# A change to a kernel

A Trainium2 kernel in raw Bass. Each change is traced through the code before it is run; then its result is given, and at the end why.

## The inputs

From the reference program:

~~~python
kernel_name = 'mk_macaron_d1_jaxref_r8_966d9e'
~~~

The reference program's inputs, by name, type and shape:

~~~text
L0_attn_hidden_states: float32 [16, 256, 128]
L0_attn_Wq: float32 [128, 128]
L0_attn_Wk: float32 [128, 128]
L0_attn_Wv: float32 [128, 128]
L0_attn_Wb: float32 [128, 4]
L0_attn_conv_q_w: float32 [128, 4]
L0_attn_conv_k_w: float32 [128, 4]
L0_attn_conv_v_w: float32 [128, 4]
L0_attn_ms_w3: float32 [128, 3]
L0_attn_ms_w15: float32 [128, 15]
L0_attn_ms_w31: float32 [128, 31]
L0_attn_kernel_mix_w: float32 [96, 32]
L0_attn_channel_mixer_w: float32 [128, 128]
L0_attn_fusion_w1: float32 [140, 256]
L0_attn_fusion_b1: float32 [256]
L0_attn_fusion_w2: float32 [256, 12]
L0_attn_fusion_b2: float32 [12]
L0_attn_o_norm_w: float32 [32]
L0_attn_Wo: float32 [128, 128]
L0_ffn_gate_w: float32 [8, 128]
L0_ffn_wi_gate: float32 [8, 512, 128]
L0_ffn_wi_up: float32 [8, 512, 128]
L0_ffn_wo: float32 [8, 128, 512]
~~~

## The kernel

This version passes the check below. Parts that the changes do not touch are left out, as marked.

~~~python
from contextlib import ExitStack
import numpy as np
import concourse.bass as bass
from concourse import mybir
F32 = mybir.dt.float32
F32R = mybir.dt.float32r
BF16 = mybir.dt.bfloat16
U32 = mybir.dt.uint32
ALU = mybir.AluOpType
ACT = mybir.ActivationFunctionType
AX = mybir.AxisListType
P = 128
BATCH, SEQ, D = 16, 256, 128
H, DH = 4, 32
CHUNK = 32
NT = BATCH * SEQ // P
# ... lines 17 to 19 left out
NCH = SEQ // CHUNK
QC = P // CHUNK
E, TOPK, F = 8, 2, 512
# ... lines 23 to 31 left out
ROWS = P // DH
# ... lines 33 to 36 left out
SEQS = GRP * P // SEQ
HALVES = 2
HCH = NCH // HALVES
NH = NCH * H
# ... lines 41 to 43 left out
NGRP = NT // GRP
NOUT = 3 * H
# ... lines 46 to 64 left out
def shape_constants():
# ... lines 66 to 68 left out
    c[:, C_HEAD:C_HEAD + H] = p[:, None] // DH == np.arange(H)[None, :]
# ... lines 70 to 97 left out
class Raw:
    def __init__(self, m):
# ... lines 100 to 108 left out
        self.mixs, self.ms31s = m.sb("mixs", [P, DH]), m.sb("ms31s", [P, ROWS])
        self.part = m.sb("part", [P, NEAR + 3, D])
        self.wb = m.sb("wb_raw", [P, H])
        self.w1s, self.w1t = (m.sb(f"w1{n}_raw", [STACK, 2 * D]) for n in "st")
        self.w1t_hi = m.sb("w1t_hi", [STACK, 2 * D], F32R)
    def loads(self, io, k):
# ... lines 115 to 121 left out
        ] + [(self.w1s[CHUNK * i:CHUNK * i + NOUT, :], io.w1[D:D + NOUT, :]) for i in range(2)] \
          + [(self.w1t[2 * CHUNK:2 * CHUNK + NOUT, :], io.w1[D:D + NOUT, :])] \
          + [(self.onorm[DH * h:DH * h + DH, :], io.onorm.rearrange("(d a) -> d a", a=1)) for h in range(H)]
    def mix_loads(self, io):
        return [(self.mixT[DH * h:DH * h + DH, 3 * DH * h:3 * DH * h + 3 * DH], io.mixT) for h in range(H)]
# ... lines 127 to 138 left out
    def split_taps(self, pool, k, folded):
        pool.tensor_copy(k.wb_hi[:].rearrange("p (h c) -> p h c", h=H), bc(self.wb[:].unsqueeze(2), [P, H, DH]))
# ... lines 141 to 146 left out
    def split_gates(self, pool, k, stacked):
        pool.tensor_tensor(k.w1_lo[:], self.w1[:], k.w1_hi[:], ALU.subtract)
        pool.tensor_tensor(k.wb_lo[:].rearrange("p (h c) -> p h c", h=H), bc(self.wb[:].unsqueeze(2), [P, H, DH]),
                           k.wb_hi[:].rearrange("p (h c) -> p h c", h=H), ALU.subtract)
# ... lines 151 to 154 left out
    def fold_apart(self, pool, k):
        w31 = lambda lag: self.ms31[:, LAGS - 1 - lag:LAGS - lag]
        head = lambda h: slice(h * DH, h * DH + DH)
# ... lines 158 to 165 left out
    def fold_near(self, pool, k):
        w31 = lambda lag: self.ms31[:, LAGS - 1 - lag:LAGS - lag]
        for n in range(NEAR):
            pool.tensor_scalar(self.full[:, 2 + n, 0:D - DH], self.base[:, 2, DH:D], w31(n), None, ALU.mult)
    def fold_parts(self, pool, k, folded):
        for n in range(NEAR):
            pool.tensor_scalar(self.part[:, n, DH:D], self.base[:, 1, DH:D], self.ms15[:, NEAR - 1 - n:NEAR - n], None,
                               ALU.mult)
        for n in range(3):
            last = pool.tensor_scalar(self.part[:, NEAR + n, DH:D], self.base[:, 0, DH:D], self.ms3[:, 2 - n:3 - n], None,
# ... lines 176 to 178 left out
    def sum_lags(self, pool, k, folded):
        near = self.full[:, 2:PASSES, 0:D - DH]
        for n in range(0, NEAR, 3):
            last = pool.tensor_tensor(near[:, n:n + 3, :], near[:, n:n + 3, :], self.part[:, n:n + 3, DH:D], ALU.add)
        last.then_inc(folded, 1)
        pool.wait_ge(folded, 4)
        pool.tensor_tensor(near[:, 0:3, :], near[:, 0:3, :], self.part[:, NEAR:, DH:D], ALU.add).then_inc(folded, 1)
# ... lines 186 to 236 left out
def route(nc, io, keep, raw):
    k = keep
    with ExitStack() as ctx:
# ... lines 240 to 253 left out
        gap, ratio, share = sb("gap", [P, NT]), sb("ratio", [P, NT]), sb("share", [P, NT, TOPK])
# ... lines 255 to 265 left out
        sgot, later = sem("sgot"), sem("later")
# ... lines 267 to 281 left out
        def _(sp):
# ... lines 283 to 295 left out
            load_expert(sp, io, k.w, 0, later)
# ... lines 297 to 299 left out
            for dst, src in loads:
                sp.dma_start(dst, src).then_inc(later, 16)
            sp.dma_start(io.rows[SLOTS:SLOTS + 1, :], zero[0:1, 0:D]).then_inc(later, 16)
            sp.dma_start(io.wide[0:1, :], zero[0:1, 0:WIDE]).then_inc(later, 16)
# ... lines 304 to 306 left out
            clear(sp, io.token, later)
            keep_rows(2)
            keep_rows(3)
            sp.wait_ge(later, 16 * (len(loads) + 5))
        @block.vector
        def _(dve):
# ... lines 313 to 415 left out
            link(dve.reciprocal(share[:, :, 0], gap[:]))
            link(dve.tensor_tensor(share[:, :, 1], share[:, :, 0], ratio[:], ALU.mult))
            dve.scalar_tensor_tensor(k.share[:], share[:], 0.5, valid[:], ALU.mult, ALU.mult)
# ... lines 419 to 450 left out
        def _(pe):
# ... lines 452 to 512 left out
            pe.wait_ge(mgot, 16 * H)
# ... lines 514 to 539 left out
def experts(nc, io, keep, name, raw=None, spent=None):
    k = keep
    with ExitStack() as ctx:
# ... lines 543 to 556 left out
        pt, po = m.ps(f"{name}_pt", [P, 2, 512]), m.ps(f"{name}_po", [P, 2, 512])
# ... lines 558 to 601 left out
        def down_bank(tile):
            return po[:, tile % 2, 0:P]
# ... lines 604 to 651 left out
        def _(pe):
            def turn(q, part):
                if q >= E:
                    pe.wait_ge(xgot[q % NX], rows_got(q))
                elif q:
# ... lines 657 to 690 left out
            for q in range(NQ):
                pe.wait_ge(wsplit, 2 * q + 2)
                for n in range(NB):
# ... lines 694 to 703 left out
                    elif q and q < LAST and n in DOWN_AT:
# ... lines 705 to 733 left out
        def _(dve):
# ... lines 735 to 738 left out
            def low_rows(q, half):
                par = q % 2
                cols = slice(FIRST_PART, CAP) if half else slice(0, FIRST_PART)
                dve.wait_ge(evac, 2 * q + half + 1)
                if half and q // E in BY_TOKEN:
                    index(q)
                dve.tensor_tensor(xlo[par][:, cols], pt[:, half, 0:cols.stop - cols.start], xhi[par][:, cols],
                                  ALU.subtract).then_inc(xsplit, 1)
            def evacuate(tile):
# ... lines 748 to 755 left out
                elif q < E:
# ... lines 757 to 772 left out
            low_rows(0, 0)
            for q in range(NQ):
                for n in range(NB):
# ... lines 776 to 782 left out
                    elif q and q < LAST and n in EVAC_AT:
                        evacuate(CT * (q - 1) + EVAC_AT.index(n))
                    if not q and n == REST_AT:
                        low_rows(0, 1)
                    if q + 1 < NQ and n in ROWS_AT(q):
                        low_rows(q + 1, ROWS_AT(q).index(n))
# ... lines 789 to 862 left out
        part = prod[:, 0:shape[1] * shape[2]].rearrange("p (i c) -> p i c", i=shape[1])
# ... lines 864 to 867 left out
def attention(nc, io, keep, spent):
    k = keep
    UNITS, TURNS, TERMS = 6, 8, 3
    QUARTERS, QN = 4, NCH // 4
# ... lines 872 to 875 left out
    strip = lambda i: slice(i * CHUNK, i * CHUNK + CHUNK)
    with ExitStack() as ctx:
# ... lines 878 to 884 left out
        kq = sb("kq", [P, 3, NCH, SEQS, CHUNK])
# ... lines 886 to 888 left out
        kn = [sb(f"kn{i}", [P, NCH, SEQS, DH]) for i in range(2)]
        vh = sb("vh", [P, NCH, SEQS, DH])
        v = sb("v", [P, NCH, D])
        root = sb("root", [P, NCH, H])
        rn = [sb(f"rn{i}", [P, NCH, H]) for i in range(2)]
# ... lines 894 to 896 left out
        solve_u = low[:].rearrange("p a b -> p (a b)").rearrange("p (g i) -> p g i", i=CHUNK)
        solve_w = nmat
        loc = [sb(f"loc{i}", [P, NH, CHUNK]) for i in range(2)]
        u, wT = sb("u", [P, NCH, SEQS, DH]), sb("wT", [P, NCH, SEQS, CHUNK])
        state = sb("state", [P, SEQS * DH])
# ... lines 902 to 912 left out
        lg = [sb(f"lg{i}", [P, HCH * H, 3]) for i in range(2)]
        top, oss, ors = sb("ltop", [P, HCH * H]), sb("oss", [P, HCH * H]), sb("ors", [P, HCH * H])
# ... lines 915 to 925 left out
        gap, ratio, share = sb("gap", [P, GRP]), sb("ratio", [P, GRP]), sb("share", [P, GRP, TOPK])
        offset, base, lane, found = sb("offset", [P, GRP]), sb("base", [P, GRP]), sb("lane", [P, GRP]), sb("found", [P, NL])
        free = [t.bitcast(BF16) for t in (inv[:].rearrange("p a b -> p (a b)"), kn[0][:].rearrange("p n s d -> p (n s d)"),
# ... lines 929 to 933 left out
        pp = m.ps("a_pp", [P, 3, 512])
        po = m.ps("a_po", [P, 2, 512])
        pc = m.ps("a_pc", [P, 512])
        pread, pstate, plist = pc[:, 0:P], pc[:, P:2 * P], po[:, 1, 0:2 * NL]
        oback = (pp[:, 1, :], pp[:, 2, :])
        mixback = (pp[:, 1, :], pc[:])
# ... lines 940 to 950 left out
        grammed, masked, prepared, weighted = sem("grammed"), sem("masked"), sem("prepared"), sem("weighted")
        usolved, ukept, wsolved, wkept = sem("usolved"), sem("ukept"), sem("wsolved"), sem("wkept")
# ... lines 953 to 970 left out
        def _(sp):
# ... lines 972 to 988 left out
            for a in range(NGRP):
# ... lines 990 to 995 left out
                for half in range(HALVES):
                    behind(sp, zdone, 6 * a + 3 * half - 1)
                    for done, part, stack in ((vhigh, vhi, shi), (vlow, vlo, slo)):
                        sp.wait_ge(done, 2 * a + 2)
                        for r in range(ROWS):
                            at = LAGS - 1 - NEAR - r + half * P
                            sp.dma_start(stack[r * DH:r * DH + DH, :, :].bitcast(F32),
                                         part[0:DH, :, at:at + P].bitcast(F32)).then_inc(shifted, 16)
# ... lines 1004 to 1066 left out
        def _(pe):
# ... lines 1068 to 1082 left out
            def keys(a, at, count):
                for i in range(at, min(at + count, KEYS)):
                    if i < 24:
                        b, step = divmod(i, 12)
                        if step == 0:
                            pe.wait_ge(xhigh, 2 * a + b + 1)
                            pe.wait_ge(xlow, 2 * a + b + 1)
                        convolve(a, 1, b, step)
                    elif i < 30:
                        b, step = divmod(i - 24, TERMS)
                        if step == 0:
                            pe.wait_ge(silued, UNITS * a + 1 + b)
                        x, w = ((xhi, k.wb_hi), (xlo, k.wb_hi), (xhi, k.wb_lo))[step]
                        mm = pe.matmul(pz[:, b, :].rearrange("p (s l) -> p s l", s=2), w[:],
                                       x[a % 2][:, 2 * b:2 * b + 2, PAD:PAD + SEQ], start=(step == 0), stop=(step == 2))
                        if step == 2:
                            mm.then_inc(bprojected, 1)
                    else:
                        b, step = divmod(i - 30, 12)
                        if step == 0:
                            pe.wait_ge(tanhed, 2 * a + 1 + b)
                        convolve(a, 0, b, step)
                return min(at + count, KEYS)
            def values(a, at, count):
                for i in range(at, min(at + count, VALUES)):
# ... lines 1108 to 1111 left out
                    elif step == 0:
# ... lines 1113 to 1115 left out
            def scales(q, at, count):
                a, half = divmod(q, 2)
                for i in range(at, min(at + count, SCALES)):
# ... lines 1119 to 1127 left out
                    elif first and half and a + 1 < NGRP:
                        pe.wait_ge(silued, UNITS * (a + 1) + 3 + bank)
                    elif first and half:
                        pe.wait_ge(zkept, 6 * a + 3 - bank)
                    elif first:
                        pe.wait_ge(silued, UNITS * a + 6 - bank)
                        pe.wait_ge(vlow, 2 * a + 2)
                    if kind == Z_STACKED:
                        x, w = ((shi, k.lag_hi), (slo, k.lag_hi), (shi, k.lag_lo))[term]
                        start = 0
                    else:
                        x, w = ((vhi, k.lag_hi), (vlo, k.lag_hi), (vhi, k.lag_lo))[term]
                        start = LAGS - 1 - lag + half * P
                    mm = pe.matmul(pz[:, bank, :].rearrange("p (s l) -> p s l", s=SEQS), w[:, kind + lag, :],
                                   x[:, :, start:start + P], start=first, stop=last)
                    if last:
                        mm.then_inc(zdone, 1)
                return min(at + count, SCALES)
            def lengths(a, b):
                pe.wait_ge(squared, 2 * a + b + 1)
                if not b:
                    behind(pe, mskept, 2 * a - 1)
                for n in range(NCH):
                    mm = pe.matmul(pp[64 * b:64 * b + 64, 1, n * H:n * H + H],
                                   sq[:, n, :, :].rearrange("p s c -> p (s c)"),
                                   k.const[:, C_HEAD:C_HEAD + H], start=True, stop=True)
                mm.then_inc(sumsq, 1)
            def chunks(ap, n):
                return ap[:, n, :, :].rearrange("p s c -> p (s c)")
            def turn_values(g, half):
                if half:
                    pe.wait_ge(vkept, 2 * g + 1)
                else:
                    behind(pe, posread, g)
# ... lines 1162 to 1212 stand in the diff
                pe.wait_ge(stated, 7 * g + n)
                if n == 1:
                    pe.wait_ge(wkept, 2 * g + 1)
                if n == HCH:
                    pe.wait_ge(wkept, 2 * g + 2)
                for s in range(SEQS):
                    for h in range(H):
                        mm = pe.matmul(pread[strip(h), strip(s)], wT[strip(h), n, s, :], state[strip(h), strip(s)],
                                       start=True, stop=True)
                mm.then_inc(reads, 1)
                for s in range(SEQS):
                    at = (n % HCH * SEQS + s) * DH
                    for h in range(H):
                        pe.matmul(po[strip(h), n // HCH, at:at + DH], kq[strip(h), g % 2 * 2, n, s, :],
                                  state[strip(h), strip(s)], start=(n == HCH and s == 0), stop=False,
                                  skip_group_check=True)
            def update(g, n):
                if n:
                    pe.wait_ge(subbed, 7 * g + n)
                else:
                    pe.wait_ge(ukept, 2 * g + 1)
                    behind(pe, okept, 2 * g)
                    behind(pe, crossed, 2 * g - 1)
                if n < NCH - 1:
                    for s in range(SEQS):
                        for h in range(H):
                            mm = pe.matmul(pstate[strip(h), strip(s)], kn[g % 2][strip(h), n, s, :],
                                           u[strip(h), n, s, :], start=True, stop=True)
                    mm.then_inc(updated, 1)
                for s in range(SEQS):
                    at = (n % HCH * SEQS + s) * DH
                    for h in range(H):
                        mm = pe.matmul(po[strip(h), n // HCH, at:at + DH], loc[g % 2][strip(h), n * SEQS + s, :],
                                       u[strip(h), n, s, :], start=(n == 0 and s == 0), stop=True,
                                       skip_group_check=True)
                mm.then_inc(outs, 1)
            def turn_outputs(q):
# ... lines 1250 to 1253 left out
                elif half:
                    pe.wait_ge(ukept, 2 * g + 2)
                elif g + 1 < NGRP:
# ... lines 1257 to 1262 left out
            def channels(q):
# ... lines 1264 to 1270 left out
                for i in range(HCH):
                    for n, part in enumerate(z):
                        mm = pe.matmul(pp[:, 1, i * P:i * P + P], chunks(part, half * HCH + i), k.chan[:, n, :],
                                       start=(n == 0), stop=(n == 2))
                mm.then_inc(chaned, 1)
            def turn_means(q):
# ... lines 1277 to 1281 left out
                for i in range(HCH):
                    mm = pe.transpose(pp[0:STACK, 1, i * P:i * P + P], mean[:, i, :], ident)
                mm.then_inc(meanturned, 1)
            def hide(q, f):
# ... lines 1286 to 1288 left out
                elif f and not half:
                    pe.wait_ge(mskept, q + 2)
                elif not half:
                    pe.wait_ge(vkept, 2 * g + 2)
                pe.wait_ge(meanlow, q + 1)
                bank = pp[:, f, :]
# ... lines 1295 to 1301 left out
            def logits(q):
                pe.wait_ge(gelued, 2 * q + 2)
                for i in range(HCH):
                    for f in range(2):
                        mm = pe.matmul(pp[:, 0, i * NOUT:i * NOUT + NOUT], chunks(hdn[:, f, :, :, :], i), k.w2[:, f, :],
# ... lines 1307 to 1316 left out
            def output(q):
# ... lines 1318 to 1322 left out
                for s in range(SEQS):
                    mm = pe.matmul(pp[:, 0, s * P:s * P + P], oT[:, s, :, :].rearrange("p n c -> p (n c)"), k.wout[:],
                                   start=True, stop=True)
                mm.then_inc(done, 1)
            def route_turn(r, half):
# ... lines 1328 to 1330 left out
                elif half:
# ... lines 1332 to 1334 left out
                bank = pz[:, 0, :] if r == NGRP - 1 and not half else pp[:, 0, :]
# ... lines 1336 to 1338 left out
            def route_score(r, first=0, last=GRP):
# ... lines 1340 to 1342 left out
                bank = po[:, 0, :] if r == NGRP - 1 else pp[:, 0, :]
# ... lines 1344 to 1346 left out
                if last == GRP:
                    mm.then_inc(scored, 1)
            def list_spots(r):
                pe.wait_ge(marked, r + 1)
                if not r:
                    pe.wait_ge(crossed, 2 * NGRP)
                for j in range(GRP):
                    at = r * GRP + j
                    mm = pe.matmul(plist, by_lane(r)[:, j, :], spots(r)[:, j, :, :].rearrange("p t a -> p (t a)"),
                                   start=(at == 0), stop=(at == NT - 1))
                mm.then_inc(listed, 1)
            def route_count(r):
                pe.wait_ge(counted, r + 1)
                pe.wait_ge(read_scores, r + 1)
                flat = hot[:].rearrange("p a b c -> p a (b c)")
                ppos = pp[:, 0, :]
                pe.matmul(ppos[:, 0:GRP * TOPK * E], k.upper[:], flat, start=True, stop=False)
                for j in range(GRP - 1):
                    pe.matmul(ppos[:, (j + 1) * TOPK * E:GRP * TOPK * E], k.ones[:],
                              bc(flat[:, j:j + 1, :], [P, GRP - 1 - j, TOPK * E]), start=False, stop=False)
                pe.matmul(ppos[:, 0:GRP * TOPK * E], k.ones[:], bc(seen[r % 2][:], [P, GRP, TOPK * E]),
                          start=False, stop=True).then_inc(placed, 1)
            def idle(g, count):
                if g == NGRP - 1:
                    keep_clock(pe, k, pz[:, 1, :], count)
            def stage(g):
# ... lines 1373 to 1400 stand in the diff
                        turn_values(g, f - 11)
                    if here and f == 11:
# ... lines 1403 to 1409 stand in the diff
                    if here:
                        read(g, n)
                    slot(2 * n)
                    if here:
                        update(g, n)
                    slot(2 * n + 1)
                assert not ahead or (at["keys"], at["values"]) == (KEYS, VALUES)
                assert not here or at["scales"] == SCALES
                part = 0
                filler = lambda count: scales(2 * a, part, count) if ahead else 0
                if here:
                    hide(2 * g, 0)
                    turn_outputs(2 * g + 1)
                    hide(2 * g, 1)
                part = filler(6)
                idle(g, 4)
                if here:
                    logits(2 * g)
                part = filler(4)
                if here:
                    turn_means(2 * g + 1)
                part = filler(6)
                idle(g, 9)
                if here:
                    hide(2 * g + 1, 0)
                    hide(2 * g + 1, 1)
                part = filler(9)
                idle(g, 4)
                if here:
                    logits(2 * g + 1)
                part = filler(SCALES)
                for r in range(0 if ahead else NGRP - 1):
                    list_spots(r)
                idle(g, 12)
                if here:
                    turn_mixture(2 * g)
                idle(g, 3)
                if here:
                    output(2 * g)
                if ahead:
                    channels(2 * a)
                if g + 2 < NGRP:
                    turn(g + 2)
                idle(g, 12)
                if here and not ahead:
                    route_turn(g, 0)
# ... lines 1456 to 1467 stand in the diff
            VALUES_AT = (0, 0, 0, 0, 0, 0, 0, 0, 0, 0, 0, 0, 0, 0, 12, 12)
            VALUES_FIRST = (0, 0, 0, 0, 0, 0, 8, 8, 8)
            pe.wait_ge(chain, 1)
            keep_clock(pe, k, pz[:, 1, :], 32)
            turn(0)
            for g in range(-1, NGRP):
                stage(g)
            last = NGRP - 1
            route_score(last, 0, 2)
            route_turn(last, 1)
            route_score(last, 2, 4)
            route_score(last, 4, GRP)
            idle(last, 12)
            route_count(last)
            idle(last, 10)
            list_spots(last)
            idle(last, 24)
        @block.vector
        def _(dve):
            steps = Steps(dve, chain)
            link = steps.done
            tile = lambda a, j: k.x[:, a * GRP + j, :]
            by_head = lambda ap: ap.rearrange("p n (h d) -> p (n h) d", h=H)
            lanes = [P, QN * SEQS, CHUNK]
            def combine(a, c):
                if c:
                    dve.wait_ge(loaded[min(a, 1)], 16 * (NGRP - 1) if a else 16)
                elif a:
                    dve.wait_ge(k.fetched, 16 * GRP * (a + 1))
                aside = (c == 0) == (a > 0)
                for j in range(GRP):
                    row = second[:, j, :] if aside else k.xn[:, a * GRP + j, 0:D]
                    last = dve.scalar_tensor_tensor(tile(a, j), row, k.share[:, a * GRP + j, c:c + 1], tile(a, j),
# ... lines 1501 to 1521 left out
            def low_rows(a, b):
                dve.wait_ge(xhigh, 2 * a + b + 1)
                part = lambda ap: ap[:, 2 * b:2 * b + 2, PAD:PAD + SEQ]
                dve.tensor_tensor(part(xlo[a % 2]), pz[:, b, :].rearrange("p (s l) -> p s l", s=2), part(xhi[a % 2]),
                                  ALU.subtract).then_inc(xlow, 1)
# ... lines 1527 to 1534 left out
            def cross_keys(a):
                dve.wait_ge(silued, UNITS * a + 2)
                dve.transpose(flat(kn[a % 2][:]), flat(kq[:, 1, :, :, :])).then_inc(kkept, 1)
            def cross_values(a):
                dve.wait_ge(silued, UNITS * a + 6)
                link(dve.transpose(flat(vh[:]), flat(v32[:])))
                heads = vh[:].rearrange("p n s d -> p (n s) d")
                dve.tensor_tensor(heads, heads, bc(bvk[:, 0, :].unsqueeze(2), [P, NH, DH]), ALU.mult).then_inc(vready, 1)
            def sum_keys(a):
                dve.wait_ge(ksquared, a + 1)
                dve.tensor_reduce(ksum[:], both(inv[:]).rearrange("p (m d) -> p m d", d=DH), AX.X,
                                  ALU.add).then_inc(ksummed, 1)
            def betas(a):
                dve.wait_ge(tanhed, 2 * a + 2)
                behind(dve, wsolved, 2 * a)
                link(dve.transpose(both(nmat[:]), both(low[:])))
                dve.tensor_scalar(beta[:], both(nmat[:])[:, 0:NH * CHUNK:CHUNK], 0.5, 0.5, ALU.mult, ALU.add)
            def weights(a):
                dve.wait_ge(krooted, a + 1)
                link(dve.reciprocal(ksum[:], ksum[:]))
                link(dve.tensor_tensor(bvk[:, 0, :], beta[:], ksum[:], ALU.mult))
                dve.scalar_tensor_tensor(bvk[:, 2, :], bvk[:, 0, :], -1.0, ksum[:], ALU.mult, ALU.mult)
                link(dve.tensor_tensor(bvk[:, 1, :], bvk[:, 0, :], ksum[:], ALU.mult))
            def mask(a, j):
                dve.wait_ge(grammed, QUARTERS * a + j + 1)
                part = lambda t: pp[:, 2, :].rearrange("p (m t c) -> p m t c", t=2, c=CHUNK)[:, :, t, :]
                own = slice(j * QN * SEQS, (j + 1) * QN * SEQS)
                dve.tensor_tensor(low[:].rearrange("p e m -> p m e")[:, own, :], part(1 - a % 2),
                                  bc(bvk[:, 2, own].unsqueeze(2), lanes), ALU.mult)
                dve.tensor_tensor(loc[a % 2][:, own, :], part(a % 2),
                                  bc(k.const[:, C_INC:C_INC + CHUNK].unsqueeze(1), lanes), ALU.mult).then_inc(masked, 1)
            def invert_first(first, last):
                dve.wait_ge(subchain, 2)
                dve.wait_ge(factored, 1)
                substitute(dve, link, nmat, inv, prod, first, last)
                if last == CHUNK - 1:
                    dve.sem_inc(inverted, 1)
            def factors(a):
                dve.wait_ge(masked, QUARTERS * a + QUARTERS)
                dve.transpose(both(nmat[:]), both(low[:])).then_inc(factored, 1)
            def query_lengths(a):
                dve.wait_ge(measured, a + 1)
                dve.reciprocal(rn[a % 2][:], root[:])
# ... lines 1578 to 1583 stand in the diff
            def keep_w(g, half):
                dve.wait_ge(wsolved, 2 * g + half + 1)
                dve.tensor_copy(flat(wT[:, half * HCH:half * HCH + HCH, :, :]), po[:, 1, :]).then_inc(wkept, 1)
            def subtract(g, n):
                if n in (1, HCH):
                    dve.wait_ge(ukept, 2 * g + 1 + n // HCH)
                dve.wait_ge(reads, 7 * g + n)
                now = u[:, n, :, :].rearrange("p s d -> p (s d)")
                dve.tensor_tensor(now, now, pread, ALU.subtract).then_inc(subbed, 1)
            def advance(g, n):
                dve.wait_ge(updated, 7 * g + n + 1)
                if n:
                    dve.tensor_tensor(state[:], state[:], pstate, ALU.add).then_inc(stated, 1)
                else:
                    dve.tensor_copy(state[:], pstate).then_inc(stated, 1)
            def cross_outputs(q):
                dve.wait_ge(outs, 4 * q + 4)
                dve.transpose(flat(oraw), po[:, q % 2, :]).then_inc(crossed, 1)
            def scale_out(q):
                g, half = divmod(q, 2)
                dve.wait_ge(returned, q + 1)
                dve.tensor_tensor(delta[half][:].rearrange("p n (h d) -> p n h d", h=H),
                                  oback[half].rearrange("p (n h d) -> p n h d", n=HCH, h=H),
                                  bc(rn[g % 2][:, half * HCH:half * HCH + HCH, :].unsqueeze(3), [P, HCH, H, DH]),
                                  ALU.mult).then_inc(oscaled, 1)
            def means(q):
                g, half = divmod(q, 2)
# ... lines 1611 to 1615 left out
                for i, src in enumerate((ms[q % 3][:], delta[half][:], v[:, own, :])):
                    last = dve.tensor_reduce(mean[:, :, i * H:i * H + H],
                                             src.rearrange("p n (h d) -> p n h d", h=H), AX.X, ALU.add,
# ... lines 1619 to 1623 left out
            def low_means(q):
# ... lines 1625 to 1627 left out
                dve.scalar_tensor_tensor(part, pp[rows, 1, :], 1.0 / DH, part, ALU.mult,
                                         ALU.subtract).then_inc(meanlow, 1)
            def lower(q):
                dve.wait_ge(gated, q + 1)
                part = lg[q % 2]
                link(dve.tensor_tensor(part[:].rearrange("p (n h) b -> p n (h b)", n=HCH),
                                       pp[:, 0, 0:HCH * NOUT].rearrange("p (n b) -> p n b", n=HCH),
                                       bc(k.b2[:].unsqueeze(1), [P, HCH, NOUT]), ALU.add))
                link(dve.tensor_reduce(top[:], part[:], AX.X, ALU.max))
                dve.tensor_tensor(part[:], part[:], bc(top[:].unsqueeze(2), [P, HCH * H, 3]),
                                  ALU.subtract).then_inc(lowered, 1)
            def mixture(q):
                half = q % 2
                part = lg[q % 2]
                weight = lambda i: bc(part[:, :, i:i + 1], [P, HCH * H, DH])
# ... lines 1643 to 1646 left out
                link(dve.tensor_tensor(part[:], part[:], bc(top[:].unsqueeze(2), [P, HCH * H, 3]), ALU.mult))
# ... lines 1648 to 1655 left out
            def rescale(q):
# ... lines 1657 to 1659 left out
                dve.tensor_tensor(by_head(delta[half][:]), by_head(delta[half][:]),
                                  bc(ors[:].unsqueeze(2), [P, HCH * H, DH]), ALU.mult).then_inc(scaled, 1)
            def add_output(q):
# ... lines 1663 to 1665 left out
                dve.tensor_tensor(x, x, pp[:, 0, :].rearrange("p (s d) -> p s d", s=SEQS), ALU.add).then_inc(added, 1)
            def pick(r):
                dve.wait_ge(scored, r + 1)
                scores = po[:, 0, 0:GRP * E] if r == NGRP - 1 else pp[:, 0, 0:GRP * E]
# ... lines 1670 to 1689 left out
            def shares(r):
# ... lines 1691 to 1693 left out
                link(dve.reciprocal(share[:, :, 0], gap[:]))
                link(dve.tensor_tensor(share[:, :, 1], share[:, :, 0], ratio[:], ALU.mult))
                dve.tensor_scalar(k.xn[:, own, D + 1:ROW], share[:], 0.5, None, ALU.mult).then_inc(shared, 1)
            def assign(r):
                own = slice(r * GRP, (r + 1) * GRP)
                dve.wait_ge(placed, r + 1)
                dve.tensor_tensor(hits[:], pp[:, 0, 0:GRP * TOPK * E].rearrange("p (a b) -> p a b", b=E),
# ... lines 1701 to 1712 left out
            def even(g, n):
                a, r = g + 1, g - 1
                ahead, here, past, later = a < NGRP, g >= 0, r >= 0, g + 2 < NGRP
                if past and n == 0:
                    statistics(r, rmv, rvaried)
                if later and n == 1:
# ... lines 1719 to 1734 left out
            def odd(g, n):
                a, r = g + 1, g - 1
                ahead, here, past, later = a < NGRP, g >= 0, r >= 0, g + 2 < NGRP
# ... lines 1738 to 1747 left out
                if later and n == 1:
                    statistics(g + 2, mv, varied)
                if here and n == 2:
                    keep_w(g, 1)
# ... lines 1752 to 1758 left out
                        normalise(g + 2, mv, std, rstd, rooted, normed, GRP // 2, GRP)
                if past and n == 3:
                    one_hot(r)
                if ahead and n == 4:
                    mask(a, 3)
                    factors(a)
                if ahead and not here and n == 4:
                    low_values(a, 0)
                    low_values(a, 1)
                    invert_first(0, 12)
                    cross_values(a)
                    invert_first(12, CHUNK - 1)
                if here and n == 4:
                    cross_outputs(2 * g)
                if ahead and n == 5:
                    query_lengths(a)
                if later and here and n == 5:
                    normalise(g + 2, mv, std, rstd, rooted, normed)
                if here and n == 6:
                    means(2 * g)
                if here and n == 7:
                    low_means(2 * g)
                if ahead and here and n == 7:
                    low_values(a, 0)
            def stage(g):
                a, r = g + 1, g - 1
# ... lines 1785 to 1796 stand in the diff
                if here:
                    cross_outputs(2 * g + 1)
                if here and not ahead:
                    find(2)
                    mark(2)
                if ahead and here:
                    low_values(a, 1)
                if here:
                    scale_out(2 * g + 1)
                    means(2 * g + 1)
                if here:
                    lower(2 * g)
                    low_means(2 * g + 1)
                if here:
                    mixture(2 * g)
                if here:
                    sums(2 * g)
                    lower(2 * g + 1)
                if ahead and here:
                    cross_values(a)
                if here:
                    rescale(2 * g)
                    mixture(2 * g + 1)
                if here:
                    sums(2 * g + 1)
                    add_output(2 * g)
                if here:
                    rescale(2 * g + 1)
                if here and not ahead:
                    dve.wait_ge(added, 2 * g + 1)
                    for j in range(0, GRP, 2):
                        dve.bn_stats(stat[:, j, :], tile(g, j))
# ... lines 1829 to 1836 stand in the diff
                dve.memset(xhi[i][:, :, 0:PAD].bitcast(F32), 0.0)
                dve.memset(xlo[i][:, :, 0:PAD].bitcast(F32), 0.0)
            for part in (vhi, vlo):
                dve.memset(part[:, :, 0:LAGS - 1].bitcast(F32), 0.0)
            for part in z:
                dve.memset(part[:, 0, :, 0:SPILL], 0.0)
            dve.memset(mean[:], 0.0)
            dve.memset(seen[0][:], 0.0)
            link(dve.memset(k.count[:], 0.0))
            link(dve.tensor_scalar(k.xn[:, :, D], k.xn[:, :, D], -float(APART), None, ALU.add))
            combine(0, 0)
            combine(0, 1)
            statistics(0, mv, varied)
            normalise(0, mv, std, rstd, rooted, normed)
            for b in range(2):
                low_rows(0, b)
            for g in range(-1, NGRP):
                stage(g)
            last = NGRP - 1
            dve.wait_ge(added, 2 * last + 2)
            statistics(last, rmv, rvaried, range(0, GRP, 2))
            dve.wait_ge(rrooted, last + 1)
            link(dve.reciprocal(rrstd[:], rstd1[:]))
            dve.scalar_tensor_tensor(offset[:], rmv[:, :, 0], -1.0, rrstd[:], ALU.mult, ALU.mult).then_inc(rfactored, 1)
            pick(last)
            one_hot(last)
# ... lines 1863 to 1870 left out
        def _(act):
# ... lines 1872 to 1880 left out
            def silu_keys(a, b):
# ... lines 1882 to 1884 left out
                act.activation(by_seq(kq[:, 1, :, :, :], b), bank(b), ACT.Silu).then_inc(silued, 1)
# ... lines 1886 to 1889 left out
            def square_keys(a):
                act.wait_ge(kkept, a + 1)
                act.activation(inv[:].rearrange("p a b -> p (a b)"), kn[a % 2][:].rearrange("p n s d -> p (n s d)"),
# ... lines 1893 to 1896 left out
            def silu_queries(a, b):
                act.wait_ge(projected, UNITS * a + b + 3)
                part = kq[:, a % 2 * 2, :, :, :]
# ... lines 1900 to 1912 left out
            def keep_values(g, half):
# ... lines 1914 to 1916 left out
                act.activation(v[:, half * HCH:half * HCH + HCH, :].rearrange("p n d -> p (n d)"), pp[:, 0, :],
                               ACT.Copy).then_inc(vkept, 1)
            def measure(a):
                act.wait_ge(sumsq, 2 * a + 2)
                act.activation(root[:].rearrange("p n h -> p (n h)"), pp[:, 1, 0:NH], ACT.Sqrt,
                               bias=k.eps[:, 1:2]).then_inc(measured, 1)
            def keep_u(g, half):
                act.wait_ge(usolved, 2 * g + half + 1)
                act.activation(u[:, half * HCH:half * HCH + HCH, :, :].rearrange("p n s d -> p (n s d)"), pp[:, 2, :],
                               ACT.Copy).then_inc(ukept, 1)
            def keep_part(q, kind, first, end, delay):
                head, at = slice(first * DH, end * DH), q % 2 * HCH
# ... lines 1929 to 1952 left out
            def keep_scales(q):
                act.wait_ge(chaned, q + 1)
                behind(act, mixed, q - 2)
                act.activation(ms[q % 3][:].rearrange("p n d -> p (n d)"), pp[:, 1, :], ACT.Copy).then_inc(mskept, 1)
            def keep_means(q):
                act.wait_ge(meanturned, q + 1)
                behind(act, hidden, 2 * q)
                act.activation(meanT[:].rearrange("p n s c -> p (n s c)"), pp[0:STACK, 1, :], ACT.Copy,
                               scale=1.0 / DH).then_inc(meankept, 1)
            def gelu(q, f):
# ... lines 1963 to 1965 left out
                act.activation(hdn[:, f, :, :, :], pp[:, f, :].rearrange("p (s n c) -> p n s c", s=SEQS, n=HCH), ACT.Gelu,
# ... lines 1967 to 1973 left out
            def root_mix(q):
                act.wait_ge(summed, q + 1)
                act.activation(ors[:], oss[:], ACT.Sqrt, bias=k.eps[:, 2:3], scale=1.0 / DH).then_inc(orooted, 1)
            def keep_mixture(q):
                act.wait_ge(oturned, q + 1)
                behind(act, done, q)
                act.activation(oT[:].rearrange("p s n c -> p n s c"),
                               mixback[q % 2].rearrange("p (n s c) -> p n s c", n=HCH, s=SEQS),
                               ACT.Copy).then_inc(okept, 1)
            def route_root(r):
                act.wait_ge(rvaried, r + 1)
                act.activation(rstd1[:], rmv[:, :, 1], ACT.Sqrt, bias=k.eps[:, 0:1]).then_inc(rrooted, 1)
            def route_keep(r, half):
                act.wait_ge(rturned, 2 * r + half + 1)
                bank = pz[:, 0, :] if r == NGRP - 1 and not half else pp[:, 0, :]
                act.activation(x2T[:, half * 512:half * 512 + 512], bank, ACT.Copy).then_inc(revac, 1)
            def route_power(r):
                act.wait_ge(gapped, r + 1)
                act.activation(ratio[:], gap[:], ACT.Exp).then_inc(rpowered, 1)
            def stage(g):
                a, r = g + 1, g - 1
                ahead, here, past, later = a < NGRP, g >= 0, r >= 0, g + 2 < NGRP
                if here:
                    keep_u(g, 0)
                if past:
                    route_root(r)
                if ahead:
# ... lines 2001 to 2012 stand in the diff
                    silu_queries(a, 0)
                if past:
                    route_power(r)
                if ahead:
                    silu_queries(a, 1)
                    root_keys(a)
                if later:
                    root_rows(g + 2)
                if here:
                    keep_apart(2 * g + 1)
                if ahead and here:
                    measure(a)
                if here:
                    keep_values(g, 0)
                    keep_stacked(2 * g + 1)
                    keep_values(g, 1)
                    keep_near(2 * g + 1)
                    keep_means(2 * g)
                if ahead:
                    silu_values(a, 0)
                    silu_values(a, 1)
                if here:
                    keep_scales(2 * g + 1)
                if ahead and not here:
                    measure(a)
                if here:
# ... lines 2039 to 2061 left out
                if later:
# ... lines 2063 to 2083 left out
class Kept:
    def __init__(self, m):
# ... lines 2086 to 2100 left out
        self.share = m.sb("share", [P, NT, TOPK])
# ... lines 2102 to 2143 left out
def channel_rows(w):
    rows = lambda h: w[h * DH:h * DH + DH]
# ... lines 2146 to 2149 left out
def shifted_lags(w31):
    lag = NEAR + np.arange(ROWS)[:, None] + ROWS * np.arange(ROWS)[None, :]
    return np.concatenate([w31[0:DH][:, LAGS - 1 - lag[r]] for r in range(ROWS)], axis=0)
def layouts(inputs):
    a = {n: np.asarray(v) for n, v in inputs.items()}
    at = lambda n: a["L0_attn_" + n]
    ff = lambda n: a["L0_ffn_" + n]
    wo = ff("wo").transpose(0, 2, 1).reshape(E, FT, P, D).transpose(0, 2, 1, 3).reshape(E, P, F)
    out = {
# ... lines 2159 to 2167 left out
        "mixs": np.tile(at("kernel_mix_w")[2 * DH:3 * DH], (ROWS, 1)), "ms31s": shifted_lags(at("ms_w31")),
# ... lines 2169 to 2182 left out
~~~

## The check

Each version is built for the chip and then run in the instruction-level simulator with its race detector on. The run must end, and the outputs must be finite and agree with the reference within bounds. A version can fail by a data race, a semaphore race, a deadlock, NaN or inf, wrong values, a read of memory that it has not written, or a refusal by the build. The simulator fills memory that was never written with NaN and refuses most reads of bytes that still belong to an earlier tile. The race detector takes semaphore waits and drains, with what follows from them, as order. Queue order serves between TensorE's matmuls and transposes, except in the row-tile case below; on another engine it does not order a compute instruction's write after an earlier compute instruction's read, whatever the distance. It also counts as data races, when nothing orders them, two engines on one PSUM bank and 32-partition quadrant, reads included; two matmuls from different row tiles of one tiling mode into one bank and quadrant; and two Pool instructions in which different Q7 cores both read or both write the same 16 partitions, the cores being counted from each operand's start partition. A wait on an engine's compute instruction covers its earlier compute instructions. Most reads of SBUF or PSUM bytes last written under another tensor's name are refused, padding included.

## Change 1, to the kernel above

~~~diff
--- before.py
+++ after.py
@@ -1162,51 +1162,49 @@
                 for i in range(HCH):
                     mm = pe.transpose(pp[:, 0, i * P:i * P + P], chunks(v32[:], half * HCH + i), ident)
                 mm.then_inc(vturned, 1)
-            def gram(a, j):
-                if j == 0:
+            def gram(a, j, i):
+                if i == 0 and j == 0:
                     pe.wait_ge(silued, UNITS * a + 4)
                     behind(pe, ukept, 2 * a)
-                else:
+                elif i == 0:
                     pe.wait_ge(masked, QUARTERS * a + j)
-                for i in range(QN):
-                    n = j * QN + i
-                    for s in range(SEQS):
-                        at = (i * SEQS + s) * 64
-                        for h in range(H):
-                            mm = pe.matmul(pp[strip(h), 2, at:at + 64].rearrange("p (t c) -> p t c", t=2),
-                                           kq[strip(h), 1, n, s, :], kq[strip(h), a % 2:a % 2 + 2, n, s, :],
-                                           start=True, stop=True)
-                mm.then_inc(grammed, 1)
-            def solve_values(g, half):
-                if half:
+                n = j * QN + i
+                for s in range(SEQS):
+                    at = (i * SEQS + s) * 64
+                    for h in range(H):
+                        mm = pe.matmul(pp[strip(h), 2, at:at + 64].rearrange("p (t c) -> p t c", t=2),
+                                       kq[strip(h), 1, n, s, :], kq[strip(h), a % 2:a % 2 + 2, n, s, :],
+                                       start=True, stop=True)
+                if i == QN - 1:
+                    mm.then_inc(grammed, 1)
+            def solve_values(g, n):
+                if n == HCH:
                     pe.wait_ge(ukept, 2 * g + 1)
-                else:
+                elif n == 0:
                     pe.wait_ge(prepared, g + 1)
                     pe.wait_ge(vready, g + 1)
                     pe.wait_ge(masked, QUARTERS * g + QUARTERS)
                     behind(pe, oscaled, 2 * g)
-                for i in range(HCH):
-                    n = half * HCH + i
-                    for s in range(SEQS):
-                        at = (i * SEQS + s) * DH
-                        for h in range(H):
-                            mm = pe.matmul(pp[strip(h), 2, at:at + DH], solve_u[strip(h), n * SEQS + s, :],
-                                           vh[strip(h), n, s, :], start=True, stop=True)
-                mm.then_inc(usolved, 1)
-            def solve_keys(g, half):
-                if half:
+                for s in range(SEQS):
+                    at = (n % HCH * SEQS + s) * DH
+                    for h in range(H):
+                        mm = pe.matmul(pp[strip(h), 2, at:at + DH], solve_u[strip(h), n * SEQS + s, :],
+                                       vh[strip(h), n, s, :], start=True, stop=True)
+                if n % HCH == HCH - 1:
+                    mm.then_inc(usolved, 1)
+            def solve_keys(g, n):
+                if n == HCH:
                     pe.wait_ge(wkept, 2 * g + 1)
-                else:
+                elif n == 0:
                     pe.wait_ge(weighted, g + 1)
                     behind(pe, crossed, 2 * g)
-                for i in range(HCH):
-                    n = half * HCH + i
-                    for s in range(SEQS):
-                        at = (i * SEQS + s) * CHUNK
-                        for h in range(H):
-                            mm = pe.matmul(po[strip(h), 1, at:at + CHUNK], kn[g % 2][strip(h), n, s, :],
-                                           solve_w[strip(h), n * SEQS + s, :], start=True, stop=True)
-                mm.then_inc(wsolved, 1)
+                for s in range(SEQS):
+                    at = (n % HCH * SEQS + s) * CHUNK
+                    for h in range(H):
+                        mm = pe.matmul(po[strip(h), 1, at:at + CHUNK], kn[g % 2][strip(h), n, s, :],
+                                       solve_w[strip(h), n * SEQS + s, :], start=True, stop=True)
+                if n % HCH == HCH - 1:
+                    mm.then_inc(wsolved, 1)
             def read(g, n):
                 if n == 0:
                     return
@@ -1373,28 +1371,47 @@
                 a, r = g + 1, g - 1
                 ahead, here, behind_it = a < NGRP, g >= 0, r >= 0
                 at = {"keys": 0, "values": 0, "scales": 0}
-                def large(f, part):
-                    share = lambda counts: (counts[f] + 1 - part) // 2 if f < len(counts) else 0
+                def large(f, part, parts):
+                    share = lambda counts: counts[f] * (part + 1) // parts - counts[f] * part // parts if f < len(counts) else 0
                     if ahead:
-                        at["keys"] = keys(a, at["keys"], share(KEYS_AT))
+                        at["keys"] = keys(a, at["keys"], share(KEYS_AT if g else KEYS_FIRST))
                     if here:
                         at["scales"] = scales(2 * g + 1, at["scales"], share(SCALES_AT if ahead else SCALES_ALONE))
                     if ahead:
                         at["values"] = values(a, at["values"], share(VALUES_AT if here else VALUES_FIRST))
+                def first_slot():
+                    if not here:
+                        return large(0, 0, 1)
+                    for n in range(HCH):
+                        if not g and not n:
+                            at["keys"] = keys(a, 0, KEYS_BEFORE)
+                        solve_values(g, n)
+                        if n:
+                            large(0, n - 1, 7)
+                    for n in range(HCH):
+                        large(0, 3 + n, 7)
+                        solve_keys(g, n)
                 def slot(f):
-                    large(f, 0)
+                    if f == 0:
+                        return first_slot()
+                    split = 3 if (here and f < 5) or (ahead and 6 <= f < 10) else 2
+                    large(f, 0, split)
                     if behind_it and f in (1, 2):
                         route_turn(r, f - 1)
-                    if here and f == 1:
-                        solve_values(g, 1)
-                    if here and f == 3:
-                        solve_keys(g, 1)
                     if behind_it and f == 4:
                         route_score(r)
                     if behind_it and f == 8:
                         route_count(r)
-                    if ahead and f in (6, 7, 8, 9):
-                        gram(a, f - 6)
+                    if split == 3:
+                        for i in range(2):
+                            if here and f in (1, 2):
+                                solve_values(g, HCH + 2 * (f - 1) + i)
+                            if here and f in (3, 4):
+                                solve_keys(g, HCH + 2 * (f - 3) + i)
+                            if ahead and f in (6, 7, 8, 9):
+                                gram(a, f - 6, i)
+                            if not i:
+                                large(f, 1, 3)
                     if ahead and f in (5, 10):
                         lengths(a, f // 5 - 1)
                     if here and f in (11, 12):
@@ -1403,7 +1420,7 @@
                         turn_outputs(2 * g)
                     if here and f == 14:
                         turn_means(2 * g)
-                    large(f, 1)
+                    large(f, split - 1, split)
                     if here and f == 15:
                         channels(2 * g + 1)
                 for n in range(NCH):
@@ -1456,12 +1473,10 @@
                 if here:
                     turn_mixture(2 * g + 1)
                 idle(g, 3)
-                if ahead:
-                    solve_values(a, 0)
                 if here:
                     output(2 * g + 1)
-                if ahead:
-                    solve_keys(a, 0)
+            KEYS_BEFORE = 12
+            KEYS_FIRST = (12, 3, 3, 10, 14)
             KEYS_AT = (12, 8, 12, 8, 14)
             SCALES_AT = (0, 0, 0, 0, 0, 6, 6, 5, 5, 5, 6, 6, 6, 6)
             SCALES_ALONE = (4, 4, 4, 4, 4, 4, 4, 4, 4, 4, 4, 4, 3)
@@ -1578,6 +1593,7 @@
             def prepare(a):
                 dve.wait_ge(inverted, a + 1)
                 dve.transpose(solve_u.rearrange("p g i -> p i g"), inv[:]).then_inc(prepared, 1)
+            def prepare_keys(a):
                 dve.wait_ge(prepared, a + 1)
                 dve.tensor_tensor(solve_w[:], solve_u, bc(bvk[:, 1, :].unsqueeze(2), [P, NH, CHUNK]),
                                   ALU.mult).then_inc(weighted, 1)
@@ -1785,12 +1801,12 @@
                 ahead, here, past, later = a < NGRP, g >= 0, r >= 0, g + 2 < NGRP
                 if past:
                     dve.wait_ge(added, 2 * r + 2)
-                if here:
-                    keep_w(g, 0)
                 for n in range(NCH):
                     if here and n:
                         subtract(g, n)
                     even(g, n)
+                    if here and not n:
+                        keep_w(g, 0)
                     if here and n < NCH - 1:
                         advance(g, n)
                     odd(g, n)
@@ -1829,8 +1845,11 @@
                 if ahead:
                     prepare(a)
                 if later:
-                    for b in range(2):
-                        low_rows(g + 2, b)
+                    low_rows(g + 2, 0)
+                if ahead:
+                    prepare_keys(a)
+                if later:
+                    low_rows(g + 2, 1)
                 if here:
                     add_output(2 * g + 1)
             for i in range(2):
@@ -2001,12 +2020,13 @@
                     silu_keys(a, 0)
                 if past:
                     route_keep(r, 0)
-                if here:
-                    keep_u(g, 1)
                 if past:
                     route_keep(r, 1)
                 if ahead:
                     silu_keys(a, 1)
+                if here:
+                    keep_u(g, 1)
+                if ahead:
                     tanh_betas(a, 0)
                     square_keys(a)
                     tanh_betas(a, 1)
~~~

### Trace

1. Hunks in order.
- `gram(a, j, i)` emits one chunk per call (pp bank 2, `kq`, `grammed`).
- `solve_values(g, n)` (pp bank 2, `usolved`) and `solve_keys(g, n)` (po bank 1, `wsolved`) do the same.
- `large(f, part, parts)` changes the shares. `first_slot` is new, and slots 1-4 and 6-9 split in three.
- Both first-half solves leave the end of PE stage g-1 for slot 0 of stage g.
- `KEYS_BEFORE` and `KEYS_FIRST` are new.
- DVE: `prepare` is split from `prepare_keys`, `low_rows(g+2, 0)` goes between them, and `keep_w(g, 0)` moves after `even(g, 0)`.
- ACT: `keep_u(g, 1)` moves after `silu_keys(a, 1)`.

2. Are all chunks issued, with one increment per half?
- NCH=8, HCH=4, QN=2. Slot 0 issues values 0-3 and keys 0-3.
- Slot f=1 gives `HCH + 2*(f-1) + i` = 4,5 and f=2 gives 6,7. For keys, f=3 gives 4,5 and f=4 gives 6,7.
- `n % HCH == HCH - 1` fires at 3 and 7, so `usolved` and `wsolved` each gain 2 per group, as `2 * g + half + 1` expects.
- `gram` runs i=0,1 in f=6..9 and increments at i=1: four per group.
- At g=-1, f=1..4 takes split 2 and f=6..9 split 3. At the last g, f=6..9 takes split 2 and has no gram. Nothing is lost.

3. Do the filler totals reach the asserts?
- The shares are differences of `counts[f]*k//parts`, so they telescope to the full count for 1, 2, 3 or 7 parts. Slot 0 uses parts 0,1,2 at n=1,2,3, then 3..6.
- `KEYS_AT` sums to 54. At g=0, 12 + (12+3+3+10+14) = 54. At g=-1 the value is truthy and selects `KEYS_AT`, without `KEYS_BEFORE`.
- Key item 30 starts 24 convolution steps (b=0,1 of 12), giving 54 in all.
- Scales: both tuples still sum to 51. `first_slot` reads the dict `at`, which each call updates. The names `KEYS_BEFORE` and `KEYS_FIRST` are bound before the first `stage` call.

4. Can PE slot 0 block? Take g=0.
- `keys(1, 0, 12)` waits `xhigh` 3 and `xlow` 3. DVE stage -1 gives the latter in `low_rows(1, 0)`, which depends on `turn(1)`, issued in PE stage -1.
- `solve_values(0, 0)` waits `prepared` 1, `vready` 1, `masked` 4, all from DVE stage -1.
- Keys 12..23 need `xlow` 4, from `low_rows(1, 1)`. DVE reaches it after `prepare_keys(0)`, which waits only on `prepared` 1.
- `solve_keys(0, 0)` waits `weighted` 1.
- At g=2, `oscaled` 4 and `crossed` 4 come from DVE stage 1. Slot 0 needs nothing of DVE stage g, so moving `keep_w(g, 0)` closes no loop here.
- The last stage also issues scales in slot 0, waiting on `zkept`. PE already passed `channels(2 * a)` of group g in the stage before; its hidden waits cannot be read.

5. Can ACT's new order deadlock with the keys?
- ACT runs `keep_u(g,0)`, `route_root(r)`, `silu_keys(a,0)`, `route_keep(r,0)`, `route_keep(r,1)`, `silu_keys(a,1)`, `keep_u(g,1)`, `tanh_betas(a,0)`.
- g=1: keys stand at 12 after slot 0 and 20 after slot 1. Slot 2 goes in thirds of 4: to 24, `route_turn(r,1)`, value 6, keys to 28, value 7, keys to 32.
- Item 27 waits `silued` UNITS*a+2 before value 7 is issued. With `keep_u(g,1)` still ahead of `silu_keys(a,1)` this would be a cycle. Now that silu needs only item 23 and `route_turn(r,1)`, both issued.
- Item 30 waits `tanhed`, which is behind `keep_u(g,1)`. It comes after value 7, so it is met.
- g=0: slots 1 and 2 carry items 24..29 only, and item 30 falls in slot 3. No cycle either.

6. The second halves.
- `solve_values(g, 4)` waits `ukept` 2g+1, given once `usolved` 2g+1 fired in slot 0.
- `solve_keys(g, 4)` in slot 3 waits `wkept` 2g+1. DVE gives it after `even(g, 0)`, before `advance(g, 0)`.
- `wsolved` 2g+2 now fires in slot 4, after `read(g, 2)`, where it used to fire in slot 3. `read(g, 2)` needs `stated` 7g+2 from `advance(g, 1)`.
- `keep_w(g, 1)` sits in `odd` at n=2, after `advance(g, 2)`, so it is safe.
- `betas(a)` also waits: `behind(dve, wsolved, 2 * a)`. Is it called before `advance(g, 1)`? That would hang. Its call is in omitted lines. It also needs both tanh results, the second behind `square_keys` and thus `cross_keys`. A call in `odd(g, 1)` or later closes safely; this remains the unresolved risk.

7. PSUM bank 2 of pp.
- The last user before values 0 is `turn_outputs(2g-1)`, read by `scale_out`; `behind(pe, oscaled, 2 * g)` covers it.
- `keep_u(g, 0)` reads it before value 4, by the `ukept` wait. `keep_u(g, 1)` is later now, but `gram(a, 0, 0)` waits `ukept` 2a = 2g+2. At the last g the wait `ukept, 2 * g + 2` in `turn_outputs` stands.
- Interleaved fillers write pz. The Trainium skill's PSUM page limits a `first_mm` clear to its own bank, so open convolution groups in pz keep their bits.
- The four strips take different quadrants, so row tiles do not meet in one quadrant.

8. PSUM bank 1 of po. `cross_outputs(2g-1)` is covered by `crossed` 2g. `keep_w(g, 0)` reads bank 1 while `update(g, 0)` writes bank 0. `read(g, 4)` waits `wkept` 2g+2. The bank has no overlap.

9. SBUF operands now read later: `low` (solve_u), `nmat` (solve_w), `vh`, `kn[g%2]`.
- The tanh results that `betas` reads go into `low`. ACT passes `keep_u(g, 1)` first, hence `usolved` 2g+2, which covers all value reads. PE also waited on `weighted` before that increment, so DVE's read of `solve_u` in `prepare_keys` is ordered too.
- `nmat` is guarded by `wsolved` 2a. `vh` is rewritten by `cross_values(a)` after DVE's `keep_w(g, 1)` wait. `cross_keys(a)` writes the other parity of `kn`.
- `inv` is rewritten by `square_keys(a)`, after `keep_u(g, 1)`, which follows PE's `prepared` wait.
- `u` half 1: `keep_u` waits for PE work later than the previous group's updates.

10. Did `even(g, 0)` lean on the wait in `keep_w(g, 0)`? The visible part is `statistics(r)`, preceded by `dve.wait_ge(added, 2 * r + 2)`, which covers earlier DVE instructions. Its other contents at n=0 are unseen. For ACT, `silu_keys(a, 1)` follows a convolution that PE issues after value 5, so old PE reads of `kq` are covered by the projection it consumes.

11. Weighing: counts, banks and operand lifetimes close. The riskiest access is the late `solve_u` read against the tanh write, closed by `act.wait_ge(usolved, 2 * g + half + 1)`. What is left is a possible hang if `betas` sits before `advance(g, 1)`, in unseen lines. The forecast is a pass.

Verdict before the run: it passes the check (chance of passing: 82 in 100).

### Result

The version passed the check. It also gave the right result on a Trainium2 chip.

## Why change 1 passed

A near version deadlocked:

~~~text
DeadlockException: Deadlock detected!
simulate(): machine quiescent with 22 timeline(s) still parked — deadlock:
  core 0 I-10339: parked on SemWait { wait: SyncWait { sync_type: semaphore, id: 219, ant_name: Some("a_reads"), wait_mode: sem_ge_imm, wait_value: Some(1), wait_reg: None }, receive_overhead_ns: 7 }
  core 0 I-11496: parked on SemWait { wait: SyncWait { sync_type: semaphore, id: 215, ant_name: Some("a_usolved"), wait_mode: sem_ge_imm, wait_value: Some(2), wait_reg: None }, receive_overhead_ns: 8 }
[cut]
~~~

From that version to this one:

~~~diff
--- before.py
+++ after.py
@@ -1477,5 +1477,5 @@
                     output(2 * g + 1)
             KEYS_BEFORE = 12
-            KEYS_FIRST = (12, 4, 8, 6, 12)
+            KEYS_FIRST = (12, 3, 3, 10, 14)
             KEYS_AT = (12, 8, 12, 8, 14)
             SCALES_AT = (0, 0, 0, 0, 0, 6, 6, 5, 5, 5, 6, 6, 6, 6)
@@ -2021,10 +2021,11 @@
                 if past:
                     route_keep(r, 0)
-                if here:
-                    keep_u(g, 1)
                 if past:
                     route_keep(r, 1)
                 if ahead:
                     silu_keys(a, 1)
+                if here:
+                    keep_u(g, 1)
+                if ahead:
                     tanh_betas(a, 0)
                     square_keys(a)
~~~

The tightest place is the loop between the TensorE and ScalarE queues. `silu_keys(a, 1)` frees key item 27, while `keep_u(g, 1)` waits for the `usolved` increment that value 7 gives in slot 2.

In the near version at g=0, keys stand at 24 after slot 0, and slot 1 splits 4 as 1, 1, 2. TensorE therefore reaches item 27 in slot 1 and waits for `silued` 8. ScalarE has `keep_u(0, 1)` first and parks on `a_usolved` 2. VectorE parks on `a_reads` 1, since `read(0, 1)` follows slot 1. Both printed waits fit; the TensorE wait is cut off, so it is the likely third party.

Now `silu_keys(a, 1)` stands before `keep_u(g, 1)`, so item 27 no longer needs value 7. `KEYS_FIRST` matters too. The old 8 in slot 2 splits as 2, 3, 3, so item 30 would come before value 7 and wait for `tanhed`, still behind `keep_u(0, 1)`; that mix was not run. With 3 and 3, slots 1 and 2 end at item 29. For g≥1, `KEYS_AT` puts item 30 after value 7. The rule is in the code's waits plus queue order, which the Trainium skill's PSUM page gives as strict FIFO for ScalarE.

The trace in hindsight. The forecast was right, and step 5 decided it: it found the item 27 cycle and the tanh wait at item 30. The near run confirms the cycle at g=0.

Step 10 is false for g=0: "follows a convolution that PE issues after value 5". There item 23 is issued in slot 0, before value 4; only with `KEYS_AT` does it follow value 5. The old `kq[:, 1]` reads are those of `gram` in the stage before, so the access stays safe.

Step 6 (where `betas` is called), step 4 (the scales' waits) and step 10 (the rest of `even(g, 0)`) rested on left-out lines. The pass settles them for these inputs. Step 11 ranked the late `solve_u` read above the queue cycle, which was the closer risk.

To carry over. When matmul pieces are interleaved with filler items that carry waits, find for each filler wait the instruction that meets it. Then check that nothing ahead of that instruction on its in-order queue waits for a piece issued later, separately for each first-trip count table.
